# A change to a kernel

A Trainium2 kernel in raw Bass. Each change is traced through the code before it is run; then its result is given, and at the end why.

## The inputs

The reference program's inputs, by name, type and shape:

~~~text
L0_attn_x: float32 [8, 512, 128]
L0_attn_w_qkv: float32 [128, 384]
L0_attn_w_out: float32 [128, 128]
L0_attn_b_out: float32 [128]
L0_ffn_w_gate: float32 [352, 128]
L0_ffn_w_up: float32 [352, 128]
L0_ffn_w_down: float32 [128, 352]
L1_attn_Wq: float32 [128, 128]
L1_attn_bq: float32 [128]
L1_attn_Wk: float32 [128, 128]
L1_attn_bk: float32 [128]
L1_attn_Wv: float32 [128, 128]
L1_attn_bv: float32 [128]
L1_attn_Wo: float32 [128, 128]
L1_attn_bo: float32 [128]
L1_ffn_Wr1: float32 [128, 32]
L1_ffn_br1: float32 [32]
L1_ffn_Wr2: float32 [32, 8]
L1_ffn_br2: float32 [8]
L1_ffn_Ws1: float32 [128, 512]
L1_ffn_bs1: float32 [512]
L1_ffn_Ws2: float32 [512, 128]
L1_ffn_bs2: float32 [128]
L1_ffn_We1: float32 [8, 128, 512]
L1_ffn_be1: float32 [8, 512]
L1_ffn_We2: float32 [8, 512, 128]
L1_ffn_be2: float32 [8, 128]
~~~

## The kernel

This version passes the check below. Parts that the changes do not touch are left out, as marked.

~~~python
import concourse.bass as bass
from concourse import mybir
from concourse.alu_op_type import AluOpType as ALU
from contextlib import ExitStack
FP32 = mybir.dt.float32
BF16 = mybir.dt.bfloat16
I32 = mybir.dt.int32
U32 = mybir.dt.uint32
ACT = mybir.ActivationFunctionType
AX = mybir.AxisListType
P = 128
B, T = 8, 512
NT = T // P
NH, HD = 16, 8
# ... lines 15 to 17 left out
VW = HD + 1
HG = 4
NG = NH // HG
# ... lines 21 to 24 left out
NE, FE = 9, 512
NX = NE - 1
EC = FE // P
NTILE = (2 * T + NX * (P - 1)) // P
TG = 4
NTG = (NTILE + TG - 1) // TG
NW = 6
IN_FLIGHT = 2
WROW = FE + EC + FE
EPS = 1e-5
SCALE = 1.0 / float(HD) ** 0.5
NRING, NACC, NMX = 2, 2, 2
NEX = 3
NPAIR = NH * NT // 2
SLOTS = NG * NT
LEAD = 1
M1_SLOT, XT_SLOT, Q_SLOT, K_SLOT, HT_SLOT = 2, 4, 6, 7, 11
# ... lines 42 to 48 stand in the diff
def head(g, j):
    return (g // 2 * HG + j) * 2 + g % 2
def main_rows(u):
    return slice(u * HALF, u * HALF + HALF)
def rest_rows(u):
    return slice(HALF - HD, HALF) if u else slice(HALF, HALF + HD)
def max_row(u, a):
    return HALF - HD - 2 + a if u else HALF + HD + a
def score_rows(u):
    return slice(0, P) if u else slice(0, HALF + HD + 2)
class Ring:
    def __init__(self, banks, turns):
        self.banks = banks
        self.order = {(it, name): n for n, (it, name) in enumerate((it, name) for it, names in turns for name in names)}
# ... lines 63 to 76 stand in the diff
        return [(0, pair) for pair in range(first, first + TILE_PAIRS[i])]
    return [(1, pair) for pair in range(NPAIR * (i - steps) // (NTILE - steps), NPAIR * (i + 1 - steps) // (NTILE - steps))]
def tiles_of_group(g):
    return range(TG * g, min(TG * g + TG, NTILE))
def ring_uses():
# ... lines 82 to 85 left out
    def chain(k, last):
# ... lines 87 to 89 left out
        return {1: oT[0:2], 2: oT[2:3], 3: oT[3:4], 6: ["xT1"], 7: ["r1", "v1"], 8: ["lg", "q1"], 9: ["k1"], 10: ["rank"],
                SLOTS - 1: [("H", 0)]}.get(k, [])
    def turn(it):
        last = it == B - 1
        r = [("m1", it - 1)] if it else []
        r += [] if last else ["xT0", "q0", "k0"]
        r += ["hT0", "hT1", "hT2"] + ([] if it else ["wd"]) + ["down"]
        for k in range(SLOTS):
            if 0 < it < B - 1 and maximum_of_slot(k) is not None:
# ... lines 99 to 103 left out
        for t in [] if last else range(NT):
            r += ffn_up(t)
        r += [("X", 0)]
# ... lines 107 to 114 stand in the diff
        return r
    def scores(l, slots):
        return [("E", l, k, i) for k in slots for i in range(HG // 2)]
    def pairs(it):
        last = it == B - 1
# ... lines 120 to 128 stand in the diff
    ahead += ["m0_low", "m0_high"]
# ... lines 130 to 141 stand in the diff
    ctx = ExitStack()
    with ctx:
        def sb(name, shape, dt=FP32):
            return ctx.enter_context(nc.sbuf_tensor(name, shape, dt))
        def sem(name):
            return ctx.enter_context(nc.semaphore(name))
# ... lines 148 to 176 left out
        vs0, vs1 = sb("vs0", [P, NT, NH, 2 * VW]), [sb("vs1a", [P, NT, NH, 2 * VW]), sb("vs1b", [P, NT, NH, 2 * VW])]
        qs = [sb("qs0", [P, NH, T], BF16), sb("qs1", [P, NH, T], BF16)]
        ks = [sb("ks0", [P, NH, T], BF16), sb("ks1", [P, NH, T], BF16)]
        nm = [sb("nm0", [P, NT, NH]), sb("nm1", [P, NT, NH])]
        nm_high, nm_parts = sb("nm_high", [P, NT, NH], BF16), sb("nm_parts", [P, NT, 2 * NH])
        nm_hl = sb("nm_hl", [2 * NH, T], BF16)
        ex = sb("ex", [P, NEX, HG, T])
# ... lines 184 to 207 left out
        slot_f, slot = sb("slot_f", [P, 2, NT]), [sb(f"slot{i}", [P, 2, NT], U32) for i in range(2)]
# ... lines 209 to 217 left out
        acc = [ctx.enter_context(nc.psum_tensor(f"sums{i}", [P, 512], FP32)) for i in range(NACC)]
# ... lines 219 to 221 left out
        acc_free = [sem(f"acc_free{i}") for i in range(NACC)]
# ... lines 223 to 235 left out
        stack_in = [[sem(f"stack_in{l}_{hp}") for hp in range(NH // 2)] for l in range(2)]
        rest_in = [sem("rest_in0"), sem("rest_in1")]
        nm_row_in = [sem("nm_row_in0"), sem("nm_row_in1")]
        low_rows_in = sem("low_rows_in")
        pv_done = sem("pv_done")
        nm_split = sem("nm_split")
# ... lines 242 to 245 left out
        route_consts, xs_zero = sem("route_consts"), sem("xs_zero")
        choice_ready, slots_ready = sem("choice_ready"), sem("slots_ready")
        xs_out, xs_in = [sem(f"xs_out{t}") for t in range(NT)], [sem(f"xs_in{g}") for g in range(NTG)]
        wx_in = [sem(f"wx_in{i}") for i in range(NW)]
        tile_done, os_out = sem("tile_done"), sem("os_out")
# ... lines 251 to 253 left out
        N_WEIGHT_DMAS, N_FP4_DMAS, N_STORES, N_STACK, N_ROWS = 17, 7, 16 * 8, 16 * 4, 16 * 4
# ... lines 255 to 261 left out
        def read_out(eng, part, it, name):
            bank, before = ring.at(part, it, name)
            eng.wait_ge(ring_free[bank], before + 1)
# ... lines 265 to 267 left out
        def sums_read_out(eng, part, it, name):
            bank, before = accs.at(part, it, name)
            eng.wait_ge(acc_free[bank], before + 2)
        def slots_before(l, b):
            if l == 0:
                return SLOTS * (2 * b - 1) if b else 0
            return SLOTS * (2 * b + 2) if b < B - 1 else SLOTS * (2 * b + 1)
        def ex_buffer(l, b, k):
            return (slots_before(l, b) + k) % NEX
        def maxima_split(l, b):
            if l == 0:
                return 2 * b + 1
            return 2 * b + 4 if b < B - 1 else 2 * b + 3
        def next_slots(it):
# ... lines 282 to 287 stand in the diff
        def _(sp):
            for dst, src in [(x_sb[:, :, :], None), (wqkv_sb[:, :], w_qkv), (wo_sb[0][:, :], w_out0), (wo_sb[1][:, :], woT),
                             (bo_sb[0][:, :], b_out0.partition_broadcast(P)),
# ... lines 291 to 297 left out
                if src is None:
                    sp.dma_start(dst, x[0].rearrange("(t p) c -> p t c", p=P)).then_inc(x_in, 16)
                elif src is w_qkv:
                    sp.dma_start(dst, src).then_inc(qkv0_in, 16)
                else:
                    sp.dma_start(dst, src).then_inc(weights_in, 16)
# ... lines 304 to 313 left out
            def load_x(values):
                used, row = values
                sp.wait_ge(x_used, used)
                sp.wait_ge(xn_ready[0], used)
                sp.dma_start(x_sb[:, :, :], x_rows[bass.ds(row, T), :].rearrange("(t p) c -> p t c", p=P)).then_inc(x_in, 16)
            def stack_values(l, b):
                return fixed(nth(l, b)), fixed(nth(l, b) * N_STORES)
            def store_parts(l, values):
                split, stored = values
                sp.wait_ge(qk_split, split)
                sp.wait_ge(p3_ready, split)
                by_row = scratch[l].rearrange("m h (d n) t -> m (h d) n t", n=NQK)
                last_row = rest[l].rearrange("m h d t -> m (h d) t")
                for i in range(NP):
                    n = slice(NP * i, min(NP * i + NP, NQK))
                    width = n.stop - n.start
                    sp.dma_start(by_row[0, :, n, :], parts[:, i:i + 1, 0, :].broadcast_to([P, width, T])).then_inc(scratch_out, 16)
                    sp.dma_start(by_row[1, :, n, :], parts[:, 0:width, 1, :]).then_inc(scratch_out, 16)
                for m in range(2):
                    sp.dma_start(last_row[m], parts[:, NP - 1, m, :]).then_inc(scratch_out, 16)
                sp.wait_ge(scratch_out, stored)
            def load_stacks(l, first, last):
                for h in range(first, last):
                    for m, dst in ((1, ks[l]), (0, qs[l])):
                        sp.dma_start(dst[main_rows(h % 2), h, :], scratch[l, m, h]).then_inc(stack_in[l][h // 2], 16)
                for m, dst in ((1, ks[l]), (0, qs[l])):
                    for u in range(2):
                        heads = slice(first + u, last, 2)
                        sp.dma_start(dst[rest_rows(u), heads, :], rest[l, m, heads].rearrange("h d t -> d h t")).then_inc(rest_in[l], 16)
            def read_out_values(part, it, name):
                bank, before = ring.at(part, it, name)
                return ring_free[bank], fixed(before + 1)
            def load_max_rows(l, values):
                sp.wait_ge(*values)
                max_rows_of(l, 0, NH, nm_row_in[l])
            def max_rows_of(l, first, last, done):
                for a in range(2):
                    for u in range(2):
                        r = max_row(u, a)
                        n = last - first
                        sp.dma_start(qs[l][r:r + 1, first + u:last:2, :], nm_hl[a * n + u:a * n + n:2, :]).then_inc(done, 16)
            def turn(it, part):
# ... lines 356 to 359 left out
                if it > 0:
                    load_max_rows(1, read_out_values(part, it, ("m1", it - 1)))
                if not last:
                    store_parts(0, stack_values(0, it + 1))
                    sp.wait_ge(pv_done, slots_before(0, it) + SLOTS // 2)
                    load_stacks(0, 0, NH // 2)
                    sp.wait_ge(pv_done, slots_before(0, it) + SLOTS)
                    load_stacks(0, NH // 2, NH)
                if it > 0:
                    sp.wait_ge(rest_in[1], it * (2 * N_STACK))
                store_parts(1, stacks1)
                if it > 0:
                    sp.wait_ge(pv_done, slots_before(1, it - 1) + SLOTS // 2)
                load_stacks(1, 0, NH // 2)
                if it > 0:
# ... lines 375 to 381 stand in the diff
            store_parts(0, stack_values(0, 0))
            load_stacks(0, 0, NH // 2)
            load_stacks(0, NH // 2, NH)
            sp.dma_start(w1_sb[:, :], w1).then_inc(weights_in, 16)
            sp.dma_start(w2_sb[:, :, :], w2).then_inc(weights_in, 16)
            sp.wait_ge(ones_set, 8)
            for name, first, done in (("m0_low", 0, low_rows_in), ("m0_high", NH // 2, nm_row_in[0])):
                sp.wait_ge(*read_out_values("ahead", 0, name))
                max_rows_of(0, first, first + NH // 2, done)
                if done is low_rows_in:
                    load_x(x_values(1))
            for it in range(B - 1):
                turn(it, "turn")
            turn(B - 1, "last")
        @block.gpsimd
        def _(pool):
# ... lines 398 to 422 left out
            def third_part(l, b):
                pool.wait_ge(qk_split, nth(l, b))
                for m in range(2):
                    last = pool.tensor_tensor(parts[:, 2, m, :], qk_f[:, m, :], parts[:, 1, m, :], ALU.subtract)
                last.then_inc(p3_ready, 1)
            def route_constants():
                pool.memset(ones[:, :], 1.0).then_inc(route_consts, 1)
                pool.memset(earlier[:, :], 1.0).then_inc(route_consts, 1)
                pool.memset(below[:, :, :], 1.0).then_inc(route_consts, 1)
                pool.memset(xs[:, :, :], 0.0).then_inc(route_consts, 1)
                pool.iota(tile_start[:, :], pattern=[[P, NTILE]], base=0, channel_multiplier=0,
                          allow_small_or_imprecise_dtypes=True).then_inc(route_consts, 1)
                pool.iota(row[:, :], pattern=[[0, 1]], base=0, channel_multiplier=1,
                          allow_small_or_imprecise_dtypes=True).then_inc(route_consts, 1)
                pool.wait_ge(route_consts, 6)
                pool.affine_select(out=earlier[:, :], in_=earlier[:, :], compare_op=ALU.is_gt, fill=0.0,
# ... lines 439 to 444 stand in the diff
                if n >= NW:
                    pool.wait_ge(tile_done, n - NW + 1)
                pool.indirect_dma_start(wx_sb[n % NW][:, :], None, wx, bass.IndirectOffsetOnAxis(ap=wx_row[:, i:i + 1], axis=0)).then_inc(wx_in[n % NW], 16)
            def store_tiles(part, it, g):
                bank, before = accs.at(part, it, ("O", g))
                pool.wait_ge(acc_free[bank], before + 2)
                tiles = tiles_of_group(g)
                rows = o_sorted[tiles.start * P:tiles.stop * P, :].rearrange("(i p) c -> p i c", p=P)
                pool.dma_start(rows, xs[:, tiles.start:tiles.stop, :]).then_inc(os_out, 16)
            def sort_tokens(it):
                pool.wait_ge(slots_ready, it + 1)
                for n in range(2):
                    for t in range(NT):
                        if (n, t) >= (0, IN_FLIGHT):
                            m = n * NT + t - IN_FLIGHT
                            pool.wait_ge(xs_out[m % NT], 16 * (it * 2 + m // NT + 1))
# ... lines 461 to 467 stand in the diff
                    pool.wait_ge(moe_used, it)
                for g in range(NTG):
                    tiles = tiles_of_group(g)
                    rows = x_sorted[tiles.start * P:tiles.stop * P, :].rearrange("(i p) c -> p i c", p=P)
                    pool.dma_start(xs[:, tiles.start:tiles.stop, :], rows).then_inc(xs_in[g], 16)
                for i in range(2, NW):
                    fetch_weights(it, i)
            def serve_tiles(part, it):
                for i in range(NW, NTILE):
                    fetch_weights(it, i)
                    if i - NW == TG:
                        store_tiles(part, it, 0)
                for g in range(1, NTG - 1):
                    store_tiles(part, it, g)
            def collect_tiles(it):
                pool.wait_ge(os_out, (it + 1) * 16 * NTG)
                for n in range(2):
                    for t in range(NT):
# ... lines 486 to 488 left out
                        pool.indirect_dma_start(moe[:, n, t, :], None, o_sorted, bass.IndirectOffsetOnAxis(ap=slot[it % 2][:, n, t:t + 1], axis=0)).then_inc(moe_in[t], 16)
# ... lines 490 to 492 left out
            def set_ones(l):
                for n, (rows, first, value) in enumerate([(qs[l][0:HALF], 1, 0.0), (ks[l][0:32], 1, 0.0),
                                                          (ks[l][32:HALF], 1, TWO_ONES), (ks[l][HALF:HALF + 32], 0, TWO_ONES)]):
                    pool.memset(rows[:, first:NH:2, :].bitcast(FP32), value).then_inc(ones_set, 1)
# ... lines 497 to 507 left out
            for it in range(B):
                if it < B - 1:
                    rstd_of(0, it + 1)
                if it > 0:
                    store_tiles("turn", it - 1, NTG - 1)
                if it > 0:
                    collect_tiles(it - 1)
                if it < B - 1:
                    third_part(0, it + 1)
                rstd_of(1, it)
# ... lines 518 to 523 stand in the diff
                serve_tiles("turn", it)
            store_tiles("turn", B - 1, NTG - 1)
            collect_tiles(B - 1)
# ... lines 527 to 529 left out
        def _(act):
# ... lines 531 to 534 left out
            def copy_out(part, it, name, dst, rows=P, width=T):
                bank, free = from_ring(part, it, name)
                act.copy(dst, bank[0:rows, 0:width]).then_inc(free, 1)
            def values0(part, it):
                bank, free = from_ring(part, it, "v0")
                if part != "ahead":
                    act.wait_ge(pv_done, slots_before(0, it) + SLOTS)
                act.copy(vs0[:, :, :, VW:VW + HD].rearrange("p t h d -> p (t h) d"),
                         bank[:, :].rearrange("p (n d) -> p n d", d=HD)).then_inc(free, 1)
            def gates(part, it, t):
                bank, free = from_ring(part, it, ("gate", t))
                if t == 0:
                    act.wait_ge(p3_ready, nth(0, 0) if part == "ahead" else nth(1, it))
                if t >= 2:
                    read_out(act, part, it, ("up", t - 2))
                act.activation(sg[:, t % 2, :], bank[:, 0:F0], ACT.Silu).then_inc(free, 1)
            def qk_out(l, part, it, b, m):
                if m == 0:
                    wait(act, p3_ready, nth(l, b) - 1)
                if (l, m) == (0, 0) and part != "ahead":
                    read_out(act, "turn", it - 1, ("up", NT - 1))
# ... lines 556 to 560 left out
            def ffn_hidden(part, it, chunks):
                for c in chunks:
                    n = FC[c][1]
                    copy_out(part, it, f"hT{c}", hqT[0:n, c, :], rows=n)
            def exponentials(l, part, it, b, k):
                n = slots_before(l, b) + k
                if n >= NEX:
                    act.wait_ge(pv_done, n - (NEX - 1))
# ... lines 569 to 576 stand in the diff
                    act.activation(ex[:, ex_buffer(l, b, k), 2 * i:2 * i + 2, :], mx[bank][:, :, :], ACT.Exp, scale=SCALE).then_inc(mx_free[bank], 1)
            def max_rows(l, part, it, b):
                if l == 1:
                    act.wait_ge(nm_row_in[0], min(b + 2, B) * N_ROWS)
                else:
                    wait(act, nm_row_in[1], (b - 1) * N_ROWS)
                copy_out(part, it, ("m1", b) if l else "m0", nm_hl[:, :], rows=2 * NH)
            def sorted_tokens(part, it, g):
                copy_out(part, it, ("X", g), xsT[:, g % 2, 0:len(tiles_of_group(g)) * P], width=len(tiles_of_group(g)) * P)
            def tile_silu(part, it, i):
                n = it * NTILE + i
                bank, free = from_ring(part, it, ("Ht", i))
# ... lines 589 to 595 stand in the diff
                tiles = tiles_of_group(g)
                act.wait_ge(tile_done, it * NTILE + tiles.stop)
                bank = accs.at(part, it, ("O", g))[0]
                act.copy(xs[:, tiles.start:tiles.stop, :].rearrange("p i c -> p (i c)"), acc[bank][:, 0:len(tiles) * P]).then_inc(acc_free[bank], 1)
# ... lines 600 to 603 left out
            def turn(it, part):
                last = part == "last"
                for k in range(LEAD, SLOTS):
                    exponentials(0, part, it, it, k)
                    if k == M1_SLOT and it > 0:
                        max_rows(1, part, it, it - 1)
                    if k == XT_SLOT and not last:
                        copy_out(part, it, "xT0", xnT[0][:, :])
# ... lines 612 to 644 left out
                for c in range(EC):
                    bank, free = from_ring(part, it, ("H", c))
                    act.activation(ex[:, free_buffer(it, "shared"), c, :], bank[:, :], ACT.Silu, bias=b1_sb[:, c:c + 1]).then_inc(free, 1)
                copy_out(part, it, "wT", w9T[:, :], rows=NE)
                if it > 0:
                    copy_out(part, it, ("aT", 1), attT[:, :])
                for t in [] if last else range(NT):
                    gates(part, it, t)
                act.wait_ge(pv_done, next_slots(it))
                sorted_tokens(part, it, 0)
# ... lines 655 to 670 stand in the diff
            for a, w in ((0, w_gate), (3, w_up)):
                for c, (f, n) in enumerate(FC):
                    act.dma_start(work[0:n, (a + c) * P:(a + c + 1) * P], w[f:f + n, :]).then_inc(fp4_in, 16)
            act.dma_start(work[:, 6 * P:6 * P + F0], w_down).then_inc(fp4_in, 16)
            copy_out("ahead", 0, "xT0", xnT[0][:, :])
            qk_out(0, "ahead", 0, 0, 0)
            qk_out(0, "ahead", 0, 0, 1)
            values0("ahead", 0)
            for name, dst in (("wg", wgT), ("wu", wuT)):
                copy_out("ahead", 0, name, dst[:, :], width=F0)
            copy_out("ahead", 0, "xqT", xqT[:, :])
            for t in range(NT):
                gates("ahead", 0, t)
            copy_out("ahead", 0, "m0_low", nm_hl[0:NH, :], rows=NH)
            act.wait_ge(low_rows_in, N_ROWS)
            copy_out("ahead", 0, "m0_high", nm_hl[0:NH, :], rows=NH)
            for k in range(LEAD):
                exponentials(0, "ahead", 0, 0, k)
            act.wait_ge(weights_in, 16 * N_WEIGHT_DMAS)
# ... lines 690 to 696 stand in the diff
        def _(dve):
            def from_ring(part, it, name):
                bank, before = ring.at(part, it, name)
                dve.wait_ge(ring_full[bank], before + 1)
                return rb[bank], ring_free[bank]
            def norm_stats(l, b):
# ... lines 703 to 707 left out
                dve.drain()
                for t in range(NT):
                    dve.bn_aggr(mv[:, t, :], stats[:, t, :])
                dve.drain()
# ... lines 712 to 718 left out
            def split_qk(l, part, it, b, step):
                if step == 0:
                    wait(dve, scratch_out, (nth(l, b) - 1) * N_STORES)
                    read_out(dve, part, it, f"k{l}")
                    dve.tensor_copy(parts[:, 0, :, :], qk_f[:, :, :])
                dve.drain()
                if step == 1:
                    dve.tensor_tensor(qk_f[:, :, :], qk_f[:, :, :], parts[:, 0, :, :], ALU.subtract)
                if step == 2:
                    dve.tensor_copy(parts[:, 1, :, :], qk_f[:, :, :]).then_inc(qk_split, 1)
# ... lines 729 to 733 left out
            def quantize(dst, src, n):
# ... lines 735 to 740 left out
                dve.drain()
                dve.tensor_scalar(qsc[:, 0:nb], amax[:, 0:nb], 1.0 / 6.0, 1e-12, ALU.mult, ALU.max)
                dve.drain()
                dve.reciprocal(qrs[:, 0:nb], qsc[:, 0:nb])
                dve.drain()
                dve.tensor_scalar(qrs[:, 0:nb], qrs[:, 0:nb], 1.0 - 2.0 ** -23, None, ALU.mult)
                dve.drain()
                dve.tensor_tensor(d3, s3, each(qrs), ALU.mult)
                dve.drain()
                dve.tensor_scalar(e2d.bitcast(I32), dst.bitcast(I32), 0x7F800000, None, ALU.bitwise_and)
                dve.drain()
                dve.tensor_scalar(e2d, e2d, 1.0, 1.5 * 2.0 ** 22, ALU.max, ALU.mult)
                dve.drain()
                dve.tensor_tensor(dst, dst, e2d, ALU.add)
                dve.drain()
                dve.tensor_tensor(dst, dst, e2d, ALU.subtract)
                dve.drain()
                return dve.tensor_tensor(d3, d3, each(qsc), ALU.mult)
            def quantize_x(b):
                dve.drain()
# ... lines 761 to 778 left out
            def split_maxima(l, first, last):
                n = last - first
                dve.drain()
                dve.tensor_copy(nm_high[:, :, 0:n], nm[l][:, :, first:last])
                dve.drain()
                dve.tensor_copy(nm_parts[:, :, 0:n], nm_high[:, :, 0:n])
                dve.tensor_tensor(nm_parts[:, :, n:2 * n], nm[l][:, :, first:last], nm_high[:, :, 0:n], ALU.subtract).then_inc(nm_split, 1)
            def sums_out(l, part, it, b, n):
                dve.wait_ge(pv_done, slots_before(l, b) + (n + 1) * (2 * NT))
                bank = accs.at(part, it, ("pv", l, n))[0]
                dve.tensor_copy(pv_sb[:, n, :], acc[bank][:, :]).then_inc(acc_free[bank], 1)
            def attention_out(l, part, it):
                for t in range(0, NT, 2):
# ... lines 792 to 795 left out
                    dve.drain()
                    dve.tensor_tensor(att[:, t:t + 2, :].rearrange("p t (i q d) -> p (t i) q d", q=2, d=HD), heads[:, :, :, 0:HD],
                                      r.unsqueeze(3).broadcast_to([P, NH, 2, HD]), ALU.mult).then_inc(free, 1)
# ... lines 799 to 803 left out
            def router(part, it):
# ... lines 805 to 807 left out
                dve.drain()
                for t in range(NT):
                    dve.max(lsort[:, t, :], lg[:, t, :])
                dve.drain()
                dve.tensor_tensor(le[:, :, :], lsort[:, :, :], lsort[:, :, 0:1].broadcast_to([P, NT, 8]), ALU.subtract).then_inc(lgd_ready, 1)
            def choose(part, it):
                for t in range(NT):
                    dve.max_index(lidx[:, t, :], lsort[:, t, :], lg[:, t, :])
                dve.drain()
                dve.tensor_copy(lidxf[:, :, :], lidx[:, :, :])
                dve.drain()
# ... lines 819 to 821 left out
                dve.drain()
                dve.tensor_tensor(choices[:, :, :], chosen[:, 0, :, :], chosen[:, 1, :, :], ALU.add).then_inc(choice_ready, 1)
            def first_places(part, it):
# ... lines 825 to 827 left out
                dve.drain()
                dve.tensor_scalar(padded[:, :], padded[:, :], ROUND, None, ALU.subtract)
                dve.drain()
                dve.tensor_tensor(padded_below[:, :, :], below[:, :, :], padded[:, :].unsqueeze(1).broadcast_to([P, NX, NX]), ALU.mult)
                dve.drain()
                dve.tensor_reduce(start[:, :], padded_below[:, :, :], AX.X, ALU.add)
                dve.drain()
# ... lines 835 to 837 left out
            def places(part, it):
                dve.drain()
                dve.tensor_tensor(place_b[:, :, :], place[:, :, :], chosen[:, 0, :, :], ALU.add)
                dve.tensor_reduce(tile_row[:, :], starts_by[:, :, :], AX.X, ALU.add)
                dve.drain()
# ... lines 843 to 845 left out
                dve.drain()
# ... lines 847 to 849 left out
                dve.drain()
                dve.tensor_copy(slot[it % 2][:, :, :], slot_f[:, :, :]).then_inc(slots_ready, 1)
            def gate_difference(part, it):
                dve.wait_ge(le_ready, it + 1)
                dve.tensor_reduce(gsum[:, :], le[:, :, :], AX.X, ALU.add)
                dve.drain()
                dve.reciprocal(gsum[:, :], gsum[:, :])
                dve.drain()
                dve.tensor_tensor(gpair[:, :, :], le[:, :, 0:2], gsum[:, :].unsqueeze(2).broadcast_to([P, NT, 2]), ALU.mult)
                dve.drain()
                dve.tensor_tensor(e2[:, :], gpair[:, :, 0], gpair[:, :, 1], ALU.subtract).then_inc(gd_ready, 1)
            def router_weights(part, it):
# ... lines 862 to 864 left out
                dve.drain()
                for n, dst in ((0, wa), (1, wb)):
                    dve.tensor_tensor(dst[:, :, :], chosen[:, n, :, :], tg[:, :, n:n + 1].broadcast_to([P, NT, NX]), ALU.mult)
                dve.drain()
                dve.tensor_tensor(w9[:, :, 1:NE], wa[:, :, :], wb[:, :, :], ALU.add).then_inc(w9_ready, 1)
            def add_sums(part, it, name):
                dve.drain()
                m = maccs[it % 2][:, :, :].rearrange("p t c -> p (t c)")
                bank = accs.at(part, it, name)[0]
                dve.tensor_tensor(m, m, acc[bank][:, :], ALU.add).then_inc(acc_free[bank], 1)
# ... lines 875 to 878 left out
            def add_experts(b, n):
# ... lines 880 to 882 left out
                dve.drain()
# ... lines 884 to 887 left out
            def turn(part, it):
                last = part == "last"
                def slot_maxima(k):
                    pair = maximum_of_slot(k)
# ... lines 892 to 919 left out
                for k in range(SLOTS):
# ... lines 921 to 929 left out
                    if k == 4:
                        dve.drain()
# ... lines 932 to 935 left out
                        add_experts(it - 1, 1)
                    if k == 7:
                        values1(part, it)
# ... lines 939 to 950 stand in the diff
                router_weights(part, it)
                if it > 0:
                    sums_out(1, part, it, it - 1, 1)
# ... lines 954 to 964 left out
                    ffn_up(part, it, t)
                    place_maxima(10 + t)
                place_maxima(14)
# ... lines 968 to 974 stand in the diff
                quantize(work[:, first:last], work[:, first:last], last - first).then_inc(fp4_done, 1)
            norm_stats(0, 0)
            dve.memset(vs0[:, :, :, :], 0.0)
# ... lines 978 to 988 stand in the diff
            dve.wait_ge(fp4_in, 16 * N_FP4_DMAS)
            dve.wait_ge(consts_set, 5)
            quantize_weights(0)
            for step in range(3):
                split_qk(0, "ahead", 0, 0, step)
# ... lines 994 to 996 left out
            for pair in range(2):
                maxima(0, "ahead", 0, pair)
            for t in range(NT):
                ffn_up("ahead", 0, t)
                maxima(0, "ahead", 0, t + 2)
            for pair in range(NT + 2, NPAIR):
                if pair == NPAIR // 2:
                    split_maxima(0, 0, NH // 2)
# ... lines 1005 to 1011 stand in the diff
            sums_out(1, "turn", B, B - 1, 0)
            add_experts(B - 1, 0)
            add_experts(B - 1, 1)
            sums_out(1, "turn", B, B - 1, 1)
            attention_out(1, "turn", B)
            add_projection(1, "turn", B, B - 1)
        @block.tensor
        def _(pe):
# ... lines 1020 to 1023 left out
            def transpose_tiles(part, it, name, src, cols=P):
                bank, full = to_ring(part, it, name)
                for t in range(NT):
                    last = pe.transpose(bank[0:cols, t * P:(t + 1) * P], src(t), ident[:, :])
                last.then_inc(full, 1)
            def product(part, it, name, lhsT, rhs, rows=P, width=T):
                bank, full = to_ring(part, it, name)
                pe.matmul(bank[0:rows, 0:width], lhsT, rhs, start=True, stop=True).then_inc(full, 1)
# ... lines 1032 to 1083 left out
            def maxima(l, part, it, b, pair):
                hp, t = pair // NT, pair % NT
                if t == 0:
                    pe.wait_ge(stack_in[l][hp], (b + 1) * N_STACK)
                bank, full = to_pair(part, it, ("M", l, pair))
                products(l, bank[:, 0, :], 2 * hp, t)
                products(l, bank[:, 1, :], 2 * hp + 1, t).then_inc(full, 1)
            def products(l, bank, h, t):
                r = main_rows(h % 2)
                return pe.matmul(bank, qs[l][r, h, t * P:(t + 1) * P], ks[l][r, h, :], start=True, stop=True)
            def tile_maxima(part, it, h, t):
                if (h % 2, t) == (0, 0):
                    pe.wait_ge(stack_in[0][h // 2], (it + 2) * N_STACK)
                bank, full = to_ring(part, it, ("T", h, t))
                products(0, bank[:, :], h, t).then_inc(full, 1)
# ... lines 1099 to 1107 stand in the diff
            def weighted_sums(l, part, it, b, k):
                g, s = k // NT, k % NT
                n, q = g // 2, g % 2
                if q == 0 and s == 0:
                    to_sums(part, it, ("pv", l, n))
                bank = accs.at(part, it, ("pv", l, n))[0]
                if l == 1 or k >= LEAD:
                    pair_read_out(pe, part, it, ("E", l, k, HG // 2 - 1))
                else:
                    pair_read_out(pe, "turn", it - 1, ("E", l, k, HG // 2 - 1))
                values = (vs1[b % 2] if l else vs0)[:, :, :, :].rearrange("p t h c -> p (t h c)")
                for j in range(HG):
                    start = (s * NH + head(g, j)) * (2 * VW) + (1 - q) * VW
                    last = pe.matmul(acc[bank][32 * j:32 * j + 2 * VW, :], values[:, start:start + 2 * VW], ex[:, ex_buffer(l, b, k), j, :],
                                     start=q == 0 and s == 0, stop=q == 1 and s == NT - 1, tile_position=(0, 32 * j))
                last.then_inc(pv_done, 1)
            def scores(l, bank, k, j):
                h, s = head(k // NT, j), k % NT
                r = score_rows(h % 2)
                return pe.matmul(bank, ks[l][r, h, s * P:(s + 1) * P], qs[l][r, h, :], start=True, stop=True)
            def score_pair(l, part, it, k, i):
                bank, full = to_pair(part, it, ("E", l, k, i))
                scores(l, bank[:, 0, :], k, 2 * i)
                scores(l, bank[:, 1, :], k, 2 * i + 1).then_inc(full, 1)
# ... lines 1132 to 1179 left out
            def tile_hidden(part, it, i):
                n = it * NTILE + i
                pe.wait_ge(wx_in[n % NW], (n // NW + 1) * 16)
                if i % TG == 0:
                    read_out(pe, part, it, ("X", i // TG))
                bank, full = to_ring(part, it, ("Ht", i))
                for c in range(EC):
                    last = pe.matmul(bank[:, c * P:(c + 1) * P], wx_sb[n % NW][:, c * P:(c + 1) * P],
                                     xsT[:, i // TG % 2, i % TG * P:i % TG * P + P], start=True, stop=True)
                last.then_inc(full, 1)
            def tile_out(part, it, i):
                n = it * NTILE + i
                if i % TG == 0:
                    to_sums(part, it, ("O", i // TG))
# ... lines 1194 to 1200 stand in the diff
                last_turn = part == "last"
                for k in range(LEAD, SLOTS):
                    if k == SLOTS // 2:
                        pe.wait_ge(nm_row_in[0], it * N_ROWS + N_ROWS)
                    slot_scores(0, part, it, k)
                    if k == M1_SLOT and it > 0:
                        max_rows(1, part, it, it - 1)
                    if k == XT_SLOT and not last_turn:
                        norm0(part, it, it + 1)
                    if k == Q_SLOT and not last_turn:
                        q0(part, it)
                    if k == K_SLOT and not last_turn:
# ... lines 1213 to 1288 left out
                for t in [] if last_turn else range(NT):
                    ffn_up(part, it, t)
                    place_maxima(10 + t)
                sorted_tokens(part, it, 0)
                place_maxima(14)
# ... lines 1294 to 1315 stand in the diff
                tile_out(part, it, NTILE - 1)
            def slot_maxima(part, it, k):
                pair = maximum_of_slot(k)
                if part == "last" or pair is None:
                    return
                if it == 0:
                    maxima(0, part, it, it + 1, pair)
                else:
                    for tile in tiles_of_pair(pair):
                        tile_maxima(part, it, *tile)
            def scores1(part, it, b, k):
# ... lines 1327 to 1332 stand in the diff
            norm0("ahead", 0, 0)
            q0("ahead", 0)
            k0("ahead", 0)
            v0("ahead", 0)
            pe.wait_ge(vec_set, 1)
            for n, (name, a) in enumerate((("wg", 0), ("wu", 3))):
                pe.wait_ge(fp4_done, n + 2)
                bank, full = to_ring("ahead", 0, name)
# ... lines 1341 to 1343 left out
            quantized_x("ahead", 0, 0)
            for pair in range(2):
                maxima(0, "ahead", 0, 0, pair)
            read_out(pe, "ahead", 0, "wu")
            for t in range(NT):
                ffn_up("ahead", 0, t)
# ... lines 1350 to 1368 stand in the diff
            heads_transposed(1, "turn", B)
            attention_transposed(1, "turn", B)
            projection(1, "turn", B)
def kernel(**inputs):
# ... lines 1373 to 1396 left out
    x_sorted = nc.dram_tensor("x_sorted", (NTILE * P, P), FP32, kind="Internal").ap()
    o_sorted = nc.dram_tensor("o_sorted", (NTILE * P, P), FP32, kind="Internal").ap()
# ... lines 1399 to 1401 left out
~~~

## The check

Each version is built for the chip and then run in the instruction-level simulator with its race detector on. The run must end, and the outputs must be finite and agree with the reference within bounds. A version can fail by a data race, a semaphore race, a deadlock, NaN or inf, wrong values, a read of memory that it has not written, or a refusal by the build. The simulator fills memory that was never written with NaN and refuses most reads of bytes that still belong to an earlier tile.

## Change 1, to the kernel above

~~~diff
--- before.py
+++ after.py
@@ -42,7 +42,10 @@
 PLACES = 15
 TILE_PAIRS = [2]
 SLOT_PAIRS = NPAIR - PLACES - sum(TILE_PAIRS)
-M0_TILE, LAST_M1_TILE = 4, NTILE - 2
+M0_TILE = 4
+LAST_PAIR_TILES = 5
+LAST_ROWS = {LAST_PAIR_TILES + 1: "m1_low", 2 * LAST_PAIR_TILES + 1: "m1_high"}
+LAST_SLOT_TILE = NTILE - SLOTS // 2
 WEIGHT_PIECES = [0, P, 3 * P, 6 * P, 6 * P + F0]
 ROUND = 1.5 * 2.0 ** 30
 TWO_ONES = 1.0 + 127 * 2.0 ** -16
@@ -63,14 +66,20 @@
     def at(self, part, it, name):
         n = self.order[-1 if part == "ahead" else it, name]
         return n % self.banks, n // self.banks
+def alone(it):
+    return it == 0 or it == B - 1
 def maximum_of_slot(k):
     return k - 1 if 1 <= k <= SLOT_PAIRS else None
 def tiles_of_pair(pair):
     return [(pair // NT * 2 + u, pair % NT) for u in range(2)]
+def last_slot(i):
+    return i - LAST_SLOT_TILE if i >= LAST_SLOT_TILE else None
 def maxima_of_tile(it, i):
     if it == B - 1:
-        pairs = range(NPAIR * i // LAST_M1_TILE, NPAIR * (i + 1) // LAST_M1_TILE) if i < LAST_M1_TILE else range(0)
-        return [(1, pair) for pair in pairs]
+        first, half = (0, i) if i < LAST_PAIR_TILES else (NPAIR // 2, i - LAST_PAIR_TILES)
+        n = NPAIR // 2
+        pairs = range(n * half // LAST_PAIR_TILES, n * (half + 1) // LAST_PAIR_TILES) if half < LAST_PAIR_TILES else range(0)
+        return [(1, first + pair) for pair in pairs]
     steps = len(TILE_PAIRS)
     if i < steps:
         first = SLOT_PAIRS + PLACES + sum(TILE_PAIRS[:i])
@@ -107,8 +116,8 @@
         for i in range(NTILE):
             if i == M0_TILE and not last:
                 r += ["m0"]
-            if i == LAST_M1_TILE and last:
-                r += [("m1", it)]
+            if i in LAST_ROWS and last:
+                r += [LAST_ROWS[i]]
             r += [("Ht", i)]
             if i % TG == TG - 2 and i // TG + 1 < NTG:
                 r += [("X", i // TG + 1)]
@@ -120,9 +129,18 @@
         r = scores(0, range(LEAD, SLOTS))
         r += scores(1, range(SLOTS)) if it else [("M", 0, pair) for pair in range(SLOT_PAIRS)]
         r += [] if last else [("M", 0, SLOT_PAIRS + n) for n in range(PLACES)]
+        if last:
+            return r
         for i in range(NTILE):
             r += [("M", *pair) for pair in maxima_of_tile(it, i)]
-        return r if last else r + scores(0, range(LEAD))
+        return r + scores(0, range(LEAD))
+    def last_pairs():
+        steps = []
+        for i in range(NTILE):
+            steps += [(B - 1, [("M", *pair) for pair in maxima_of_tile(B - 1, i)])]
+            if last_slot(i) is not None:
+                steps += [(B, scores(1, [last_slot(i)]))]
+        return steps
     ahead = ["xT0", "q0", "k0", "v0", "wg", "wu", "xqT"]
     for t in range(NT):
         ahead += ffn_up(t)
@@ -130,12 +148,14 @@
     def sums(l):
         return [("pv", l, n) for n in range(NB)]
     def accs(it):
-        return sums(0) + (sums(1) if it else []) + ["o"] + [("O", g) for g in range(NTG)]
+        tiles = [("O", g) for g in range(NTG if it < B - 1 else 2)]
+        return sums(0) + (sums(1) if it else []) + ["o"] + tiles
+    last_accs = [(B, sums(1)[0:1]), (B - 1, [("O", 2)]), (B, sums(1)[1:2]), (B - 1, [("O", 3)])]
     turns = range(B)
     return (Ring(NRING, [(-1, ahead), *[(it, turn(it)) for it in turns], (B, projection(1))]),
-            Ring(NACC, [*[(it, accs(it)) for it in turns], (B, sums(1))]),
+            Ring(NACC, [*[(it, accs(it)) for it in turns], *last_accs]),
             Ring(NMX, [(-1, [("M", 0, pair) for pair in range(NPAIR)] + scores(0, range(LEAD))),
-                       *[(it, pairs(it)) for it in turns], (B, scores(1, range(SLOTS)))]))
+                       *[(it, pairs(it)) for it in turns], *last_pairs(), (B, scores(1, range(SLOTS // 2, SLOTS)))]))
 def two_layers(nc, x, w_qkv, w_out0, b_out0, w_gate, w_up, w_down, wqT, wkT, wvT, woT, bq, bk, bv, bo,
                wr1, br1, wr2, br2, w1, b1, w2, b2, wx, scratch, rest, x_sorted, o_sorted, out):
     ring, accs, mxs = ring_uses()
@@ -282,6 +302,10 @@
             return slots_before(0, it + 1) if it < B - 1 else slots_before(1, it)
         def free_buffer(it, user):
             return (next_slots(it) + (1 if user == "shared" else 2)) % NEX
+        def tiles_buffer(it):
+            if it == B - 1:
+                return qs[0][:, 0:NH // 2, :].bitcast(FP32).rearrange("p (c a) t -> p c (a t)", c=EC)
+            return ex[:, free_buffer(it, "tiles"), :, :]
         block = ctx.enter_context(nc.Block())
         x_rows, out_rows = x.rearrange("b t c -> (b t) c"), out.rearrange("b t c -> (b t) c")
         @block.sync
@@ -375,7 +399,9 @@
                     sp.wait_ge(pv_done, slots_before(1, it - 1) + SLOTS)
                 load_stacks(1, NH // 2, NH)
                 if last:
-                    load_max_rows(1, read_out_values(part, it, ("m1", it)))
+                    for first, name in ((0, "m1_low"), (NH // 2, "m1_high")):
+                        read_out(sp, part, it, name)
+                        max_rows_of(1, first, first + NH // 2, nm_row_in[1])
                 else:
                     load_max_rows(0, read_out_values(part, it, "m0"))
             sp.wait_ge(ones_set, 4)
@@ -439,6 +465,11 @@
                                    base=0, pattern=[[1, P]], channel_multiplier=-1).then_inc(route_consts, 1)
                 pool.affine_select(out=below[:, :, :], in_=below[:, :, :], compare_op=ALU.is_gt, fill=0.0,
                                    base=0, pattern=[[1, NX], [-1, NX]], channel_multiplier=0).then_inc(route_consts, 1)
+                for values in vs1:
+                    pool.memset(values[:, :, :, :], 0.0).then_inc(route_consts, 1)
+                pool.wait_ge(route_consts, 10)
+                for values in vs1:
+                    pool.memset(values[:, :, :, VW + HD:2 * VW], 1.0).then_inc(route_consts, 1)
                 pool.dma_start(x_sorted.rearrange("(i p) c -> p i c", p=P), xs[:, :, :]).then_inc(xs_zero, 16)
             def fetch_weights(it, i):
                 n = it * NTILE + i
@@ -461,7 +492,8 @@
                         pool.indirect_dma_start(x_sorted, bass.IndirectOffsetOnAxis(ap=slot[it % 2][:, n, t:t + 1], axis=0), xn[1][:, t, :], None).then_inc(xs_out[t], 16)
                 fetch_weights(it, 0)
                 fetch_weights(it, 1)
-                third_part(1, it)
+                if not alone(it):
+                    third_part(1, it)
                 for t in range(NT):
                     pool.wait_ge(xs_out[t], 16 * (it * 2 + 2))
                 if it > 0:
@@ -518,6 +550,8 @@
                 residual1(it)
                 if it < B - 1:
                     residual0(it + 1)
+                if alone(it):
+                    third_part(1, it)
                 sort_tokens(it)
                 if it > 0:
                     store_out(it - 1, it)
@@ -569,8 +603,8 @@
                 if (l, b) == (1, B - 1) or l == 0 and b > 0:
                     if k == 1:
                         act.wait_ge(o_done, b + l)
-                    if k == 2:
-                        act.wait_ge(tile_done, (b + l) * NTILE)
+                    if k == 2 and l == 0:
+                        act.wait_ge(tile_done, b * NTILE)
                 for i in range(HG // 2):
                     bank, before = mxs.at(part, it, ("E", l, k, i))
                     act.wait_ge(mx_full[bank], before + 1)
@@ -589,7 +623,7 @@
                 if n >= TG:
                     act.wait_ge(tile_done, n - TG + 1)
                 for c in range(EC):
-                    last = act.activation(ex[:, free_buffer(it, "tiles"), c, i % TG * P:i % TG * P + P], bank[:, c * P:(c + 1) * P], ACT.Silu,
+                    last = act.activation(tiles_buffer(it)[:, c, i % TG * P:i % TG * P + P], bank[:, c * P:(c + 1) * P], ACT.Silu,
                                           bias=wx_sb[n % NW][:, FE + c:FE + c + 1])
                 last.then_inc(free, 1)
             def tiles_out(part, it, g):
@@ -655,16 +689,17 @@
                 for i in range(NTILE):
                     if i == M0_TILE and not last:
                         max_rows(0, part, it, it + 1)
-                    if i == LAST_M1_TILE and last:
-                        max_rows(1, part, it, it)
+                    if i in LAST_ROWS and last:
+                        act.wait_ge(nm_row_in[0] if i == min(LAST_ROWS) else nm_row_in[1], B * N_ROWS)
+                        copy_out(part, it, LAST_ROWS[i], nm_hl[0:NH, :], rows=NH)
                     tile_silu(part, it, i)
+                    if last and last_slot(i) is not None:
+                        exponentials(1, "turn", B, it, last_slot(i))
                     if i % TG == TG - 2 and i // TG + 1 < NTG:
                         sorted_tokens(part, it, i // TG + 1)
-                    if i % TG == 1 and i >= TG:
+                    if i % TG == (0 if last else 1) and i >= TG:
                         tiles_out(part, it, i // TG - 1)
-                if last:
-                    exponentials(1, "turn", B, it, 0)
-                else:
+                if not last:
                     exponentials(0, part, it, it + 1, 0)
                 tiles_out(part, it, NTG - 1)
             act.wait_ge(consts_set, 1)
@@ -690,7 +725,7 @@
             for it in range(B - 1):
                 turn(it, "turn")
             turn(B - 1, "last")
-            for k in range(1, SLOTS):
+            for k in range(SLOTS // 2, SLOTS):
                 exponentials(1, "turn", B, B - 1, k)
             copy_out("turn", B, ("aT", 1), attT[:, :])
         @block.vector
@@ -939,12 +974,14 @@
                     if k == 8:
                         router(part, it)
                     if k == 10:
+                        for step in range(3) if alone(it) else ():
+                            split_qk(1, part, it, it, step)
                         first_places(part, it)
                     if k == 11:
                         places(part, it)
                     if k == 12:
                         gate_difference(part, it)
-                    if 12 <= k <= 14:
+                    if 12 <= k <= 14 and not alone(it):
                         split_qk(1, part, it, it, k - 12)
                     if k == 14 and it > 0:
                         sums_out(1, part, it, it - 1, 0)
@@ -968,7 +1005,9 @@
                 for i in range(NTILE):
                     for l, pair in maxima_of_tile(it, i):
                         maxima(l, part, it, pair)
-                        if pair == NPAIR - 1:
+                        if last and pair % (NPAIR // 2) == NPAIR // 2 - 1:
+                            split_maxima(l, pair // (NPAIR // 2) * (NH // 2), (pair // (NPAIR // 2) + 1) * (NH // 2))
+                        elif pair == NPAIR - 1:
                             split_maxima(l, 0, NH)
             def quantize_weights(n):
                 first, last = WEIGHT_PIECES[n:n + 2]
@@ -978,11 +1017,6 @@
             dve.drain()
             dve.memset(vs0[:, :, :, VW + HD:2 * VW], 1.0)
             norm_apply(0, 0)
-            for values in vs1:
-                dve.memset(values[:, :, :, :], 0.0)
-            dve.drain()
-            for values in vs1:
-                dve.memset(values[:, :, :, VW + HD:2 * VW], 1.0)
             for bank in range(NACC):
                 dve.memset(acc[bank][:, :], 0.0).then_inc(acc_free[bank], 1)
             dve.memset(w9[:, :, 0:1], 1.0).then_inc(vec_set, 1)
@@ -1005,7 +1039,7 @@
                 maxima(0, "ahead", 0, pair)
             split_maxima(0, NH // 2, NH)
             dve.wait_ge(weights_in, 16 * N_WEIGHT_DMAS)
-            dve.wait_ge(route_consts, 8)
+            dve.wait_ge(route_consts, 12)
             for it in range(B - 1):
                 turn("turn", it)
             turn("last", B - 1)
@@ -1099,9 +1133,9 @@
             def max_rows(l, part, it, b):
                 pe.wait_ge(nm_split, maxima_split(l, b))
                 transpose_tiles(part, it, ("m1", b) if l else "m0", lambda t: nm_parts[:, t, :], cols=2 * NH)
-            def first_max_rows(name, half):
-                pe.wait_ge(nm_split, half)
-                transpose_tiles("ahead", 0, name, lambda t: nm_parts[:, t, 0:NH], cols=NH)
+            def half_max_rows(part, it, name, split):
+                pe.wait_ge(nm_split, split)
+                transpose_tiles(part, it, name, lambda t: nm_parts[:, t, 0:NH], cols=NH)
             def to_sums(part, it, name):
                 bank, before = accs.at(part, it, name)
                 pe.wait_ge(acc_free[bank], before + 1)
@@ -1194,7 +1228,7 @@
                 read_out(pe, part, it, ("Ht", i))
                 bank = accs.at(part, it, ("O", i // TG))[0]
                 for c in range(EC):
-                    last = pe.matmul(acc[bank][:, i % TG * P:i % TG * P + P], ex[:, free_buffer(it, "tiles"), c, i % TG * P:i % TG * P + P],
+                    last = pe.matmul(acc[bank][:, i % TG * P:i % TG * P + P], tiles_buffer(it)[:, c, i % TG * P:i % TG * P + P],
                                      wx_sb[n % NW][:, FE + EC + c * P:FE + EC + (c + 1) * P], start=c == 0, stop=c == EC - 1)
                 last.then_inc(tile_done, 1)
             def turn(part, it):
@@ -1294,22 +1328,25 @@
                 for i in range(NTILE):
                     if i == M0_TILE and not last_turn:
                         max_rows(0, part, it, it + 1)
-                    if i == LAST_M1_TILE and last_turn:
-                        max_rows(1, part, it, it)
+                    if i in LAST_ROWS and last_turn:
+                        half_max_rows(part, it, LAST_ROWS[i], maxima_split(1, it) + (i > min(LAST_ROWS)))
                     tile_hidden(part, it, i)
                     pairs = maxima_of_tile(it, i)
                     for l, pair in pairs[:2]:
                         maxima(l, part, it, it if l else it + 1, pair)
                     if i % TG == TG - 2 and i // TG + 1 < NTG:
                         sorted_tokens(part, it, i // TG + 1)
+                    slot = last_slot(i) if last_turn else None
+                    if slot is not None:
+                        scores1("turn", B, it, slot)
                     if 1 <= i < NTILE - 1:
                         tile_out(part, it, i - 1)
+                    if slot:
+                        weighted_sums(1, "turn", B, it, slot - 1)
                     for l, pair in pairs[2:]:
                         maxima(l, part, it, it if l else it + 1, pair)
                 tile_out(part, it, NTILE - 2)
-                if last_turn:
-                    scores1("turn", B, it, 0)
-                else:
+                if not last_turn:
                     pe.wait_ge(rest_in[0], (it + 2) * (2 * N_STACK))
                     pe.wait_ge(nm_row_in[0], it * N_ROWS + 2 * N_ROWS)
                     slot_scores(0, part, it, 0)
@@ -1327,6 +1364,8 @@
                 if k == 0:
                     pe.wait_ge(rest_in[1], (b + 1) * (2 * N_STACK))
                     pe.wait_ge(nm_row_in[1], (b + 1) * N_ROWS)
+                if (k, b) == (SLOTS // 2, B - 1):
+                    pe.wait_ge(nm_row_in[1], (b + 2) * N_ROWS)
                 slot_scores(1, part, it, k)
             pe.wait_ge(consts_set, 5)
             pe.wait_ge(qkv0_in, 16)
@@ -1350,19 +1389,19 @@
                 maxima(0, "ahead", 0, 0, t + 2)
             for pair in range(NT + 2, NPAIR):
                 if pair == NPAIR // 2 + 1:
-                    first_max_rows("m0_low", 1)
+                    half_max_rows("ahead", 0, "m0_low", 1)
                 maxima(0, "ahead", 0, 0, pair)
-            first_max_rows("m0_high", 2)
+            half_max_rows("ahead", 0, "m0_high", 2)
             pe.wait_ge(rest_in[0], 2 * N_STACK)
             pe.wait_ge(low_rows_in, N_ROWS)
             for k in range(LEAD):
                 slot_scores(0, "ahead", 0, k)
             pe.wait_ge(weights_in, 16 * N_WEIGHT_DMAS)
-            pe.wait_ge(route_consts, 8)
+            pe.wait_ge(route_consts, 12)
             for it in range(B - 1):
                 turn("turn", it)
             turn("last", B - 1)
-            for k in range(1, SLOTS):
+            for k in range(SLOTS // 2, SLOTS):
                 scores1("turn", B, B - 1, k)
                 weighted_sums(1, "turn", B, B - 1, k - 1)
             weighted_sums(1, "turn", B, B - 1, SLOTS - 1)
~~~

### Trace

1. Hunks in diff order.
   - Constants: `LAST_PAIR_TILES`, `LAST_ROWS`, `LAST_SLOT_TILE` replace `LAST_M1_TILE`.
   - `maxima_of_tile`: last-turn pairs are spread over tiles in two halves.
   - Ring turn: `m1_low` and `m1_high` instead of `("m1", it)`.
   - Score-bank ring (`mxs`, 2 banks): `last_pairs` mixes M and E uses. Accumulator ring: `last_accs`.
   - `tiles_buffer`: last-turn hidden tiles go to `qs[0]` as FP32.
   - SP: row DMAs in halves on `nm_row_in[1]`.
   - Pool: `vs1` memsets move here, `route_consts` reaches 12; `third_part(1, it)` moves for it = 0 and 7.
   - ACT: a `tile_done` wait is dropped for l = 1; half rows, exponentials and `tiles_out` timing change in the last turn.
   - DVE: `split_qk(1)` moves to k = 10 when alone; half splits; memsets removed.
   - PE: half transposes, slots 0 to 7 inside the tile loop, `weighted_sums`, tail loop from 8.

2. Constants by hand. NTILE = (1024 + 8·127)/128 = 15, NPAIR = 32, SLOTS = 16. So `LAST_ROWS` is {6: "m1_low", 11: "m1_high"} and `LAST_SLOT_TILE` = 7. Tiles 7 to 14 carry slots 0 to 7, and the tail carries 8 to 15. Every slot appears once. `maxima_of_tile(7, i)` for i = 0..4 cuts 16 pairs at 0, 3, 6, 9, 12, 16, and i = 5..9 does the same with 16 added. Tile 5 has 16,17,18; tile 6 has 19,20,21; tile 7 has 22,23,24; tile 9 has 28 to 31. All 32 are covered once.

3. Row halves. Do slots 0 to 7 need only low heads? `head(0, j)` gives 0,2,4,6 and `head(1, j)` gives 1,3,5,7, so yes. The low split follows pair 15 on tile 4, and PE transposes at tile 6. The high split follows pair 31. DVE can reach it only after PE has filled M 31 at tile 9, later than the transpose of `nm_parts` at tile 6. PE matmuls complete in program order by the Trainium skill's page "TensorE: Matmul & The Clock Gate", so the overwrite is closed.

4. Row semaphores. N_ROWS = 64. `nm_row_in[0]` receives 64 from `m0_high` and 64 from each of the turns 0 to 6, which is 512 = `B * N_ROWS`, the value ACT waits for at tile 6. At tile 11 ACT waits for `nm_row_in[1]` at 512. That is seven earlier row loads (448) plus the low half (64), so `nm_hl` has been read before the copy. PE's slot 8 waits for (7 + 2)·64 = 576, the high half. These agree.

5. `route_consts`: six memsets and iotas, two selects, two zeroing memsets make 10. Pool waits at 10 before the two memsets of 1.0, giving 12, and DVE and PE wait for 12. Pool's overlapping writes to `vs1` are separated by that wait.

6. `tiles_buffer` at it = 7: `qs[0][:, 0:8, :]` is [128, 8, 512] BF16, [128, 8, 256] as FP32, and (c a) with c = 4 yields [128, 4, 512]. The shape fits both users. Layer 0 has no later image at it = 7, so no new stack load targets it, and PE issued the layer 0 scores before this turn's `Ht` products that ACT waits on. No conflict is visible.

7. Accumulator order: pv 0, O2, pv 1, O3 on two banks. PE opens pv 0 with slot 0's `weighted_sums` at i = 8, O2 with `tile_out(8)` at i = 9, O3 with `tile_out(12)` at i = 13, and pv 1 with slot 8 in the tail. O3 precedes pv 1 in issue, but their banks differ: pv 1 follows pv 0, O3 follows O2. `to_sums` waits only for its own bank. O3 needs O2 freed, by ACT's `tiles_out(2)` at i = 12. No blocked pair arises from this swap.

8. The same comparison for the two `mx` banks. Can PE issue in a different order from the ring here? `last_pairs` registers, per tile, `[("M", *pair) for pair in maxima_of_tile(B - 1, i)]` and then `scores(1, [last_slot(i)])`. PE runs `for l, pair in pairs[:2]`, then `scores1("turn", B, it, slot)`, then `tile_out`, then `for l, pair in pairs[2:]`.
   - Tiles 0 to 6: `last_slot` is None, so both orders coincide.
   - Tile 7: three pairs and slot 0. With M 22 at index n, the ring has M 23 at n+1, M 24 at n+2, E(0, i=0) at n+3, E(0, i=1) at n+4.
   - PE issues M 22, M 23, E(0,0), E(0,1), and M 24 only later.

9. Bank use on tile 7. `Ring.at` gives `n % 2, n // 2`. E(0,0) shares its bank with M 23, which DVE reads out, so it can proceed. E(0,1) at n+4 shares its bank with M 24 at n+2. Its `before` is one more than the `before` of M 24, so it counts a read-out of M 24. At that moment `mx_free` of the bank stands at most at `before - 1`, since M 24 has not been issued. ACT frees a bank with one increment per E use: `.then_inc(mx_free[bank], 1)`. DVE's `maxima` for pair 24 cannot free one for a product not yet written.

10. Can another engine break it? PE's queue holds M 24 behind E(0,1). DVE stops on pair 24, waiting for its fill. ACT takes E(0,0), then waits with `act.wait_ge(mx_full[bank], before + 1)` for E(0,1). The body of `to_pair` is among the omitted lines. It takes the ring position, and the printed counterpart `to_sums` waits for its bank's earlier uses; a bank reused without such a wait would overwrite unread products in the passing loops too. The cycle is then PE on M 24's read-out, DVE on M 24's fill.

11. Remaining places. Tile 8 (pairs 25,26,27) and tile 9 (28 to 31) repeat the inversion. `split_qk(1)` at k = 10 follows `k1` (`K1` is registered at slot 9), and `third_part(1)` waits on `qk_split` before `sort_tokens`; neither wait names the sort, so no circular need appears. ACT's dropped `tile_done` wait protected the `ex` buffer that the tiles used, and the last turn's tiles now lie in `qs[0]`.

12. Weighing. Row counts, memset counts and accumulator order close. The score-bank order does not: on tile 7 of the last turn, E(1, 0, 1) is issued ahead of M 24 although its bank turn comes after it. This depends on program order alone, hence on every schedule. The forecast is a hang, with the unseen `to_pair` wait as the only remaining doubt; without it the same spot would be a bank race.

Verdict before the run: it deadlocks (chance of passing: 4 in 100).

### Result

The version deadlocked.

~~~text
DeadlockException: Deadlock detected!
simulate(): machine quiescent with 34 timeline(s) still parked — deadlock:
  core 0 I-1031: parked on SemWait { wait: SyncWait { sync_type: semaphore, id: 102, ant_name: Some("ring_free0"), wait_mode: sem_ge_imm, wait_value: Some(321), wait_reg: None }, receive_overhead_ns: 0 }
  core 0 I-16149: parked on SemWait { wait: SyncWait { sync_type: semaphore, id: 108, ant_name: Some("mx_free0"), wait_mode: sem_ge_imm, wait_value: Some(448), wait_reg: None }, receive_overhead_ns: 29 }
  core 0 I-2320: parked on SemWait { wait: SyncWait { sync_type: semaphore, id: 178, ant_name: Some("tile_done"), wait_mode: sem_ge_imm, wait_value: Some(112), wait_reg: None }, receive_overhead_ns: 8 }
  core 0 I-4913: parked on SemWait { wait: SyncWait { sync_type: semaphore, id: 106, ant_name: Some("mx_full0"), wait_mode: sem_ge_imm, wait_value: Some(449), wait_reg: None }, receive_overhead_ns: 8 }
[cut]
~~~

## Trying a fix

Steps 8 to 10 found it. E(1, 0, 1) has ring index 896, so `mx_free0` 448 counts M 24's read-out; `mx_full0` 449 fits ACT's fill wait. The message is cut; DVE's line is unprinted. Registering PE's order mends tiles 7, 8 and 9 together.

~~~diff
--- before.py
+++ after.py
@@ -138,7 +138,9 @@
         steps = []
         for i in range(NTILE):
-            steps += [(B - 1, [("M", *pair) for pair in maxima_of_tile(B - 1, i)])]
+            maxima = [("M", *pair) for pair in maxima_of_tile(B - 1, i)]
+            steps += [(B - 1, maxima[:2])]
             if last_slot(i) is not None:
                 steps += [(B, scores(1, [last_slot(i)]))]
+            steps += [(B - 1, maxima[2:])]
         return steps
     ahead = ["xT0", "q0", "k0", "v0", "wg", "wu", "xqT"]
~~~

The ring now lists the first two pairs, the slot's scores, then the remaining pairs, which is PE's order on every tile. Each use keeps one place, so later counts stand, and DVE and ACT keep their own orders. Tile 9 now holds M 30 and M 31 behind `tile_out` and `weighted_sums`, whose waits end without them. The unreached part, tiles 8 to 14 and the tail, may hide a second fault; by the printed waits it closes. Chance of passing: 85 in 100.

The patched version passed the check.

The pass confirms that the cycle is gone and that nothing in tiles 8 to 14 or the tail stops the check; the patched version was not run on a chip. The patch cures the fault: it changes only the registered turns, adds no wait and gives up no part of the change. Issuing `pairs[2:]` before `scores1` in PE's tile loop would be another place to mend; that was not run.

## Why change 1 failed

The rule comes from the code: a bank's turns must follow the order in which PE issues its products, because each product waits for the read-outs of all earlier turns of its bank. Before the change, no E was issued between the pieces of one tile's M list, so registering the list whole was right. A chip would hang too (not run), since the semaphore waits belong to the program.

The trace in hindsight. The forecast was right. Steps 8 and 9 decided it and hold. Step 10 rested on the left-out body of `to_pair`; the parked wait on `mx_free0` settles that doubt. The inversion on tiles 8 and 9, which step 11 names, was never reached by the failing run; the patched version removes it as well. Step 7's swapped accumulator order was closed soundly, and the patched version keeps it and passes.

To carry over. When new products are placed between two pieces of an existing issue loop, compare the ring's registered order with the issue order item by item, and check which swapped items share a bank.
